# A change to a kernel

A Trainium2 kernel in Tile for eight cores. Each change is traced through the code before it is run; then its result is given, and at the end why.

## The inputs

From the reference program:

~~~python
kernel_name = 'mk_rec_standalone_d1_rec_r8_6adf0b'
_drawn_inputs = setup_float32
def setup_float32(seed: int=0):
    np.random.seed(seed)
    _w = jnp.asarray
    def _rec_inputs():
        import jax
        import jax.numpy as jnp
        _rk = jax.random.key(0)
        r_x = -0.000611745 + 1.00059 * jax.random.normal(jax.random.fold_in(_rk, 1), (512, 39, 64), jnp.float32)
        return r_x
    r_x = _rec_inputs()
    def _L0_rec_setup():
        import jax, jax.numpy as jnp
        import numpy as np
        B, M, D = (1024, 39, 64)
        H1, H2 = (128, 128)
        def _cin_forward(x, Ws):
            x0 = x
            h = x
            outs = []
            for W in Ws:
                h = jnp.einsum('bid,bjd,ijh->bhd', x0, h, W)
                outs.append(h)
            out = jnp.concatenate(outs, axis=1)
            return out.sum(axis=-1)
        key = jax.random.key(0)
        kx, k0, k1 = jax.random.split(key, 3)
        x = jax.random.normal(kx, (B, M, D), dtype=jnp.float32)
        W0 = jax.random.uniform(k0, (M, M, H1), minval=-0.05, maxval=0.05, dtype=jnp.float32)
        W1 = jax.random.uniform(k1, (M, H1, H2), minval=-0.05, maxval=0.05, dtype=jnp.float32)
        return {'x': x, 'W0': W0, 'W1': W1}
    _L0_rec_all = _L0_rec_setup()
    _L0_rec_in = {k: v for k, v in _L0_rec_all.items() if k in ('W0', 'W1')}
    del _L0_rec_all
    return {'r_x': r_x, 'L0_rec_W0': _L0_rec_in['W0'], 'L0_rec_W1': _L0_rec_in['W1']}
def setup_float32(seed=0):
    import zlib
    import numpy as np
    out = dict(_drawn_inputs(seed))
    spreads = {}
    factors = {}
    for name, (base, spread) in spreads.items():
        noise = np.random.default_rng([zlib.crc32(name.encode()), seed]).standard_normal(out[name].shape)
        drawn = base * np.exp(spread * noise) if base else spread * noise
        out[name] = jnp.asarray(drawn.astype(out[name].dtype))
    for name, factor in factors.items():
        out[name] = (out[name] * factor).astype(out[name].dtype)
    return out
def setup_inputs():
    return {k: jnp.asarray(v).astype(jnp.bfloat16) for k, v in setup_float32(0).items()}
~~~

## The kernel

This version passes the check below.

~~~python
import concourse.bass as bass
import concourse.tile as tile
from concourse import mybir
BF = mybir.dt.bfloat16
F32 = mybir.dt.float32
NB, M, D, H = 64, 39, 64, 128
XW = 60
NQ = 800
GT = 4
NG = 8
NS = 20
def input_shard_spec():
    return {"r_x": (("core_a", "core_b", "hbm"), None, None)}
def mkap(base, off, dims):
    return bass.AP(base.tensor, base.offset + off, [list(base.ap[0])] + [list(d) for d in dims])
ORDER = """
d:512 d:512 d:512 d:512 d:128 xm0:pe xe0:act p0.0:dve d:512 d:352 xm1:pe xe1:act p0.1:dve p0.2:dve p1.0:pool p0.3:dve d:512 d:512
d:512 T0.0:pe p0.4:dve wa0:pe te0.0:act T0.1:pe p1.1:dve wa2:pe we0:act te0.1:dve p1.2:pool wa1:pe we2:act T0.2:pe we1:act xm2:pe
te0.2:dve d:256 wt0:pe xe2:act p1.3:dve p1.4:dve p3.0:pool d:256 wt1:pe wv0:act T1.0:pe p2.0:dve wv1:act T1.1:pe p2.1:dve
te1.0:act T1.2:pe p2.2:dve xm3:pe p3.1:pool p2.3:dve G0.0:pe xe3:act p2.4:dve te1.1:act p5.0:dve T2.0:pe p3.2:dve te1.2:act
p5.1:dve T2.1:pe te2.0:act p3.3:dve T3.0:pe p5.2:pool G1.0:pe te2.1:dve te3.0:act p3.4:dve ge0:act stk:pool T2.2:pe T5.0:pe
ge1:act p5.3:dve T3.1:pe te2.2:act p4.0:dve xm4:pe p5.4:pool te5.0:act p4.1:dve T3.2:pe G2.0:pe xe4:dve te3.1:act p4.2:dve
p7.0:pool te3.2:dve T5.1:pe ge2:act p4.3:dve T4.0:pe te5.1:act p4.4:dve T5.2:pe G3.0:pe p6.0:pool te5.2:dve te4.0:act p7.1:dve
p7.2:dve T4.1:pe ge3:act p7.3:dve T4.2:pe T7.0:pe te4.1:act p6.1:dve G5.0:pe p7.4:pool te4.2:dve p6.2:dve te7.0.1:act te7.0.0:dve
W0:pe p6.3:pool ge5:dve T7.1:pe Wv0:act T6.0:pe te7.1.0:act S0:pe p6.4:dve G4.0:pe te7.1.1:act te6.0.0:dve so0:act te6.0.1:dve
T6.1:pe ge4:act T7.2:pe T6.2:pe te6.1.1:dve te6.1.0:act G7.0:pe te6.2:act G6.0:pe te7.2:act G7.1:pe G6.1:pe G7.2:pe G6.2:pe
ge7:dve ge6:act W1:pe Wv1:act S1:pe so1:act
"""
def emit_all(tc, tasks, dummy):
    with tc.manual_schedule(engines={mybir.EngineType.PE, mybir.EngineType.DVE, mybir.EngineType.Activation, mybir.EngineType.Pool}):
        for tok in ORDER.split():
            name, eng = tok.split(":")
            if name == "d":
                dummy(int(eng))
            else:
                tasks[name].emit(eng)
def kernel(tc, ins, outs):
    nc = tc.nc
    x, w0, w1 = ins["r_x"], ins["L0_rec_W0"], ins["L0_rec_W1"]
    out = outs[0]
    ALU = mybir.AluOpType
    COPY = mybir.ActivationFunctionType.Copy
    with (
        tc.sbuf_pool(name="const", bufs=1) as cp,
        tc.sbuf_pool(name="pp", bufs=6) as pp,
        tc.sbuf_pool(name="tp", bufs=4) as tp,
        tc.psum_pool(name="pst", bufs=3) as pst,
        tc.psum_pool(name="psg", bufs=1) as psg,
        tc.psum_pool(name="pss", bufs=1) as pss,
    ):
        xi = cp.tile([M, NB, D], BF, name="xi")
        wab = cp.tile([2 * M, M, H], BF, name="wab")
        w1s = cp.tile([H, M, H], BF, name="w1s")
        def xdma(eng, lo, hi):
            eng.dma_start(out=xi[:, lo:hi, :], in_=x[lo:hi, :, :].rearrange("b i d -> i b d"))
        xdma(nc.sync, 0, 8)
        xdma(nc.scalar, 8, 16)
        nc.sync.dma_start(out=wab[0:M, :, :], in_=w0[:, :, :])
        nc.sync.dma_start(out=wab[M:2 * M, 0:16, :], in_=w0[0:16, :, :].rearrange("a b h -> b a h"))
        nc.sync.dma_start(out=wab[M:2 * M, 16:39, :], in_=w0[16:39, :, :].rearrange("a b h -> b a h"))
        xdma(nc.sync, 16, 32)
        xdma(nc.sync, 32, 64)
        nc.sync.dma_start(out=w1s[:, :, :], in_=w1[:, :, :].rearrange("i j h -> j i h"))
        sel = cp.tile([2 * M, 58], BF, name="sel")
        nc.gpsimd.memset(sel[:], 0.0)
        for k in range(3):
            nc.gpsimd.affine_select(out=sel[:], in_=sel[:], pattern=[[1, 58]], compare_op=ALU.not_equal, fill=1.0, base=M * k - 19, channel_multiplier=-1)
        ident = cp.tile([128, 128], BF, name="ident")
        nc.gpsimd.memset(ident[:], 1.0)
        nc.gpsimd.affine_select(out=ident[:], in_=ident[:], pattern=[[1, 128]], compare_op=ALU.is_equal, fill=0.0, base=0, channel_multiplier=-1)
        stk = cp.tile([128, 128], BF, name="stk")
        dm = cp.tile([128, 512], BF, name="dm")
        nc.vector.memset(dm[:].bitcast(mybir.dt.uint32), 0)
        xl = cp.tile([128, 32, XW], BF, name="xl")
        nc.vector.memset(xl[:, :, 58:60], 1.0)
        wq = cp.tile([128, NQ], BF, name="wq")
        nc.vector.memset(wq[:, 640:800].bitcast(mybir.dt.uint32), 0)
        CS = [0, 128, 256, 384, 512, 640, 672]
        ws = cp.tile([128, 7, H], BF, name="ws")
        nc.vector.memset(ws[:, 6, :].bitcast(mybir.dt.uint32), 0)
        gsb = cp.tile([128, 40, NB], BF, name="gsb")
        def evac(eng, dst, src):
            if eng == "act":
                nc.scalar.activation(dst, src, COPY)
            else:
                nc.vector.tensor_copy(dst, src)
        def evc(n):
            return {"act": (61 + n) / 1200.0 + 0.02, "dve": (62 + n) / 960.0 + 0.02}
        tasks = []
        class Task:
            def __init__(self, name, engs, prio, deps, emit, at=0.0, takes=None, frees=()):
                self.name, self.engs, self.prio, self.deps, self.emit = name, engs, prio, [d for d in deps if d], emit
                self.at, self.takes, self.frees, self.end, self.eng = at, takes, frees, None, None
                tasks.append(self)
        st = {}
        SEM = 0.12
        def mkstk(eng):
            nc.gpsimd.memset(stk[:, 32:128], 0.0)
            for k in range(4):
                nc.gpsimd.tensor_copy(stk[32 * k:32 * k + 32, 0:32], ident[32 * k:32 * k + 32, 32 * k:32 * k + 32])
        tstk = Task("stk", {"pool": 0.75}, 4, [], mkstk)
        xev = {}
        for k, (t0, n, at) in enumerate(((0, 4, 11.15), (4, 4, 11.5), (8, 8, 15.3), (16, 8, 16.2), (24, 8, 16.2))):
            def mm(eng, t0=t0, n=n, k=k):
                ps = pss.tile([128, 8, 64], F32, name="ps_s")
                st["x", k] = ps
                for j in range(n):
                    t = t0 + j
                    nc.tensor.matmul(ps[:, j, 0:58], lhsT=xi[:, 2 * t:2 * t + 2, :].rearrange("p b d -> p (b d)"), rhs=sel[0:M, :], start=True, stop=True)
            def ev(eng, t0=t0, n=n, k=k):
                evac(eng, xl[:, t0:t0 + n, 0:58], st["x", k][:, 0:n, 0:58])
            g = t0 // 4
            m = Task(f"xm{k}", {"pe": 0.05 * n}, g - 3.0, [], mm, at=at, takes="pss")
            e = Task(f"xe{k}", evc(58 * n), g - 3.0, [m], ev, frees=("pss",))
            for t in range(t0, t0 + n):
                xev[t // 4] = e
        wadd = []
        wjobs = (((0, 1), "pst"), ((2, 3), "pst"), ((4,), "pss"))
        wm_b = []
        for k, (cs, pool) in enumerate(wjobs):
            def mb(eng, k=k, cs=cs, pool=pool):
                ps = st["w", k] = pst.tile([128, 2, 512], F32, name="ps_t") if pool == "pst" else pss.tile([128, 1, 512], F32, name="ps_s")
                for j, c in enumerate(cs):
                    for il in range(8 if c < 4 else 7):
                        i = 8 * c + il
                        nc.tensor.matmul(ps[:, j, 64 * il + i:64 * il + i + 20], lhsT=wab[:, i, :], rhs=sel[:, i:i + 20], start=True, stop=True)
            def ev(eng, k=k, cs=cs):
                ps, n, c0 = st["w", k], len(cs), cs[0]
                ni = 8 if c0 < 4 else 7
                o = 19 + 8 * c0
                evac(eng, mkap(wq[:], c0 * 160 + 8, [[160, n], [8, NS - 1], [1, ni]]), mkap(ps[:, 0, :], o - 1, [[520, n], [-1, NS - 1], [65, ni]]))
                d0, s0 = mkap(wq[:], c0 * 160, [[160, n], [1, ni]]), mkap(ps[:, 0, :], o, [[520, n], [65, ni]])
                if eng == "act":
                    nc.scalar.activation(d0, s0, COPY, scale=0.5)
                else:
                    nc.vector.tensor_scalar_mul(d0, s0, 0.5)
            n = len(cs)
            m2 = Task(f"wa{k}", {"pe": 0.21 * n}, -3, [], mb, at=13.65 if k == 0 else 14.9, takes=pool)
            c1, c2 = evc(152 * n), evc(8 * n)
            wadd.append(Task(f"we{k}", {e: c1[e] + c2[e] for e in c1}, -3, [m2], ev, frees=(pool,)))
        wt, wsv = [], []
        for k, (a, b) in enumerate(((0, 4), (4, 7))):
            def wtm(eng, k=k, a=a, b=b):
                ps = st["wt", k] = pst.tile([128, 2, 512], F32, name="ps_t")[:, 0, 0:256].bitcast(BF).rearrange("p (c h) -> p c h", c=4) if k == 0 else pss.tile([128, 4, 128], BF, name="ps_s")
                for c in range(a, b):
                    nc.tensor.transpose(ps[:, c - a, :], wq[:, CS[c]:CS[c] + 128], ident[:, :])
            def wse(eng, k=k, a=a, b=b):
                ps = st["wt", k]
                if k == 0:
                    evac(eng, ws[:, 0:4, :], ps[:, 0:4, :])
                else:
                    evac(eng, ws[:, 4:6, :], ps[:, 0:2, :])
                    evac(eng, ws[96:128, 6, :], ps[96:128, 2, :])
            pool = "pst" if k == 0 else "pss"
            m = Task(f"wt{k}", {"pe": 0.1 * (b - a)}, -3, wadd, wtm, takes=pool)
            wsv.append(Task(f"wv{k}", evc(512), -3, [m], wse, frees=(pool,)))
        BATCH = {g: 1 for g in range(NG)}
        pt = {}
        npend = {}
        for g0, n in BATCH.items():
            for k in range(5):
                def pr(eng, g0=g0, n=n, k=k):
                    if k == 0:
                        st["P", g0] = pp.tile([128, 4, NQ], BF, name="P")
                    xb = 19 + g0 * GT * XW + 8 * k
                    (nc.vector if eng == "dve" else nc.gpsimd).tensor_tensor(mkap(st["P", g0][:], 160 * k, [[NQ, n * GT], [8, NS], [1, 8]]),
                                            mkap(xl[:], xb, [[XW, n * GT], [0, NS], [1, 8]]),
                                            mkap(xl[:], xb, [[XW, n * GT], [-1, NS], [1, 8]]), ALU.mult)
                prev = pt.get((g0, k - 1))
                pt[g0, k] = Task(f"p{g0}.{k}", {"dve": (66 + n * GT * 80) / 960.0, "pool": 1.36}, g0 - 2.5, [xev[g0], xev[g0 + n - 1], prev], pr,
                                 takes="pp" if k == 0 else None)
        gev = {}
        for g in range(NG):
            g0 = max(k for k in BATCH if k <= g)
            te = []
            tms = []
            for part, (a, b) in enumerate(((0, 3), (3, 6), (6, 7))):
                pool = "pst"
                def tm(eng, g=g, g0=g0, a=a, b=b, part=part):
                    if part == 0:
                        st["T", g] = tp.tile([128, 7, 2, GT, 40], BF, name="T")
                    P = st["P", g0]
                    ps = pst.tile([128, 2, 512], F32, name="ps_t")
                    st["t", g, part] = ps
                    for t in range(GT):
                        for c in range(a, b):
                            for h in range(2):
                                o = (c - a) * 160 + t * 40
                                nc.tensor.matmul(ps[:, h, o:o + 40], lhsT=P[64 * h:64 * h + 64, (g - g0) * GT + t, CS[c]:CS[c] + 128],
                                                 rhs=xl[64 * h:64 * h + 64, g * GT + t, 19:59], start=True, stop=True)
                def tv(eng, g=g, a=a, b=b, part=part):
                    n = b - a
                    evac(eng, st["T", g][:, a:b, :, :, :].rearrange("p c h t i -> p h c (t i)"),
                         st["t", g, part][:, :, 0:160 * n].rearrange("p h (c f) -> p h c f", c=n))
                m = Task(f"T{g}.{part}", {"pe": 0.30 if part < 2 else 0.1}, g + part * 0.01, [pt[g0, 2 if part == 0 else 4], tms[-1] if tms else None], tm, at=13.65,
                         takes=pool, frees=(("pp",) if part == 2 and (g == NG - 1 or g + 1 in BATCH) else ()))
                tms.append(m)
                if g >= 6 and part < 2:
                    def tvh(eng, h, g=g, a=a, b=b, part=part):
                        n = b - a
                        evac(eng, st["T", g][:, a:b, h, :, :].rearrange("p c t i -> p c (t i)"),
                             st["t", g, part][:, h, 0:160 * n].rearrange("p (c f) -> p c f", c=n))
                    te.append([Task(f"te{g}.{part}.{h}", evc(160 * (b - a)), g + part * 0.01, [m], lambda eng, h=h, f=tvh: f(eng, h), frees=((pool, 0.5),)) for h in range(2)])
                else:
                    te.append([Task(f"te{g}.{part}", evc(320 * (b - a)), g + part * 0.01, [m], tv, frees=((pool, 1),))])
            def gm(eng, g=g, part=0):
                T = st["T", g]
                if part == 0:
                    st["G", g] = (psg.tile([128, 512], F32, name="ps_g") if g % 2 == 0 else pss.tile([128, 512], F32, name="ps_s"))[:, 0:320].rearrange("p (h t i) -> p h t i", h=2, t=GT)
                ps = st["G", g]
                for c in ((0, 1, 2), (3, 4, 5), (6,))[part]:
                    nc.tensor.matmul(ps[:, :, :, :].rearrange("p h t i -> p (h t i)"), lhsT=ws[:, c, :],
                                     rhs=T[:, c, :, :, :].rearrange("p h t i -> p (h t i)"), start=c == 0, stop=c == 6)
            def gv(eng, g=g):
                evac(eng, mkap(gsb[:], 8 * g, [[1, 2], [2, GT], [NB, 40]]), st["G", g][:, :, :, :])
            m = None
            gb = "psg" if g % 2 == 0 else "pss"
            if g < 6:
                m = Task(f"G{g}.0", {"pe": 1.155}, g + 1.2, te[0] + te[1] + te[2] + wsv, lambda eng, f=gm: [f(eng, part=p) for p in range(3)], takes=gb)
            else:
                for part in range(3):
                    m = Task(f"G{g}.{part}", {"pe": 0.165 if part == 2 else 0.495}, g + 1.2, te[part] + wsv + [m], lambda eng, p=part, f=gm: f(eng, part=p), takes=gb if part == 0 else None)
            gev[g] = Task(f"ge{g}", evc(320), g, [m], gv, frees=((gb, 1),))
        mine = [cp.tile([32, 256], BF, name=f"mine{k}") for k in range(2)]
        for hf in range(2):
            def om(eng, hf=hf):
                ps = st["o", hf] = pst.tile([128, 2, 512], F32, name="ps_t")
                for i in range(M):
                    q = i % 4
                    nc.tensor.matmul(ps[32 * q:32 * q + 32, 0, 0:128], lhsT=gsb[:, i, 32 * hf:32 * hf + 32], rhs=w1s[:, i, :],
                                     start=i < 4, stop=i >= M - 4, tile_position=(0, 32 * q))
                nc.tensor.matmul(ps[0:32, 1, 0:128], lhsT=gsb[:, M, 32 * hf:32 * hf + 32], rhs=ident[:, :], start=True, stop=True, tile_position=(0, 0))
            def ov(eng, hf=hf):
                st["op", hf] = cp.tile([128, 128], BF, name=f"op{hf}")
                evac(eng, st["op", hf][:, :], st["o", hf][:, 0, 0:128])
            def os(eng, hf=hf):
                ps, w = st["o", hf], 32 if hf else 128
                nc.tensor.matmul(ps[0:w, 1, 128:256], lhsT=stk[:, 0:w], rhs=st["op", hf][:, :], start=True, stop=True, tile_position=(0, 0))
            def oe(eng, hf=hf):
                evac(eng, mine[hf][:, :], st["o", hf][0:32, 1, 0:256])
            pr = 6.5 if hf == 0 else -5
            m = Task(f"W{hf}", {"pe": 0.75}, pr, [gev[g] for g in range(4 * hf, 4 * hf + 4)], om, at=23.5, takes="pst")
            v = Task(f"Wv{hf}", evc(128), pr, [m], ov)
            m2 = Task(f"S{hf}", {"pe": 0.2}, pr, [v, tstk], os)
            Task(f"so{hf}", evc(256), pr, [m2], oe, frees=("pst",))
        def dummy(n):
            nc.tensor.matmul(scr[:, 0:n], lhsT=dm[:, 0:128], rhs=dm[:, 0:n], start=True, stop=True)
        scr = psg.tile([128, 512], F32, name="ps_g")
        emit_all(tc, {t.name: t for t in tasks}, dummy)
        every = cp.tile([32, 2, 8, 256], BF, name="every")
        for hf in range(2):
            with tc.collective(replica_groups=[list(range(8))], shared_outs=[every[:, hf, :, :]], sems=1) as cc:
                (recv,) = cc.sems
                cc.remote_dma_broadcast_einops(every[:, hf, :, :], mine[hf][:], remote_sem=recv, repeat="R p f -> S p R f")
                cc.wait_inc(recv, 16, acquire=[every[:, hf, :, :]])
            nc.sync.dma_start(out=out[:, :].rearrange("(r h p) f -> h p r f", r=8, h=2)[hf], in_=every[:, hf, :, :])
~~~

## The check

Each version is built for the chip and then run in the instruction-level simulator with its race detector on. The run must end, and the outputs must be finite and agree with the reference within bounds. A version can fail by a data race, a semaphore race, a deadlock, NaN or inf, wrong values, a read of memory that it has not written, or a refusal by the build. The simulator fills memory that was never written with NaN and refuses most reads of bytes that still belong to an earlier tile. Tile gives a tile its slot at its first write; tiles of one tag take their slots in the order in which the code first writes them, while other ready work may be reordered; a deadlock over slots is found when the kernel is built. The race detector takes semaphore waits and drains, with what follows from them, as order. Queue order serves between TensorE's matmuls and transposes, except in the row-tile case below; on another engine it does not order a compute instruction's write after an earlier compute instruction's read, whatever the distance. It also counts as data races, when nothing orders them, two engines on one PSUM bank and 32-partition quadrant, reads included; two matmuls from different row tiles of one tiling mode into one bank and quadrant; and two Pool instructions in which different Q7 cores both read or both write the same 16 partitions, the cores being counted from each operand's start partition. A wait on an engine's compute instruction covers its earlier compute instructions. Most reads of SBUF or PSUM bytes last written under another tensor's name are refused, padding included.

## Change 1, to the kernel above

~~~diff
--- before.py
+++ after.py
@@ -18,8 +18,8 @@
 d:512 T0.0:pe p0.4:dve wa0:pe te0.0:act T0.1:pe p1.1:dve wa2:pe we0:act te0.1:dve p1.2:pool wa1:pe we2:act T0.2:pe we1:act xm2:pe
 te0.2:dve d:256 wt0:pe xe2:act p1.3:dve p1.4:dve p3.0:pool d:256 wt1:pe wv0:act T1.0:pe p2.0:dve wv1:act T1.1:pe p2.1:dve
 te1.0:act T1.2:pe p2.2:dve xm3:pe p3.1:pool p2.3:dve G0.0:pe xe3:act p2.4:dve te1.1:act p5.0:dve T2.0:pe p3.2:dve te1.2:act
-p5.1:dve T2.1:pe te2.0:act p3.3:dve T3.0:pe p5.2:pool G1.0:pe te2.1:dve te3.0:act p3.4:dve ge0:act stk:pool T2.2:pe T5.0:pe
-ge1:act p5.3:dve T3.1:pe te2.2:act p4.0:dve xm4:pe p5.4:pool te5.0:act p4.1:dve T3.2:pe G2.0:pe xe4:dve te3.1:act p4.2:dve
+p5.1:dve T2.1:pe te2.0:act p3.3:dve T3.0:pe p5.2:pool G1.0:pe te2.1:pool te3.0:act p3.4:dve ge0:act stk:pool T2.2:pe T5.0:pe
+ge1:pool p5.3:dve T3.1:pe te2.2:act p4.0:dve xm4:pe p5.4:pool te5.0:act p4.1:dve T3.2:pe G2.0:pe xe4:dve te3.1:act p4.2:dve
 p7.0:pool te3.2:dve T5.1:pe ge2:act p4.3:dve T4.0:pe te5.1:act p4.4:dve T5.2:pe G3.0:pe p6.0:pool te5.2:dve te4.0:act p7.1:dve
 p7.2:dve T4.1:pe ge3:act p7.3:dve T4.2:pe T7.0:pe te4.1:act p6.1:dve G5.0:pe p7.4:pool te4.2:dve p6.2:dve te7.0.1:act te7.0.0:dve
 W0:pe p6.3:pool ge5:dve T7.1:pe Wv0:act T6.0:pe te7.1.0:act S0:pe p6.4:dve G4.0:pe te7.1.1:act te6.0.0:dve so0:act te6.0.1:dve
@@ -82,6 +82,8 @@
         def evac(eng, dst, src):
             if eng == "act":
                 nc.scalar.activation(dst, src, COPY)
+            elif eng == "pool":
+                nc.gpsimd.tensor_copy(dst, src)
             else:
                 nc.vector.tensor_copy(dst, src)
         def evc(n):
~~~

### Trace

1. The diff, in order.
 - ORDER, first changed line: `te2.1:dve` becomes `te2.1:pool`. This is the evacuation of the `pst` tile of group 2, part 1, into `st["T", 2]`, chunks 3 to 5.
 - ORDER, second changed line: `ge1:act` becomes `ge1:pool`. This is the evacuation of `st["G", 1]`, a `pss` tile under the name `ps_s`, into `gsb`.
 - `evac`: a new branch for `eng == "pool"` that calls `nc.gpsimd.tensor_copy(dst, src)`.
 No tile, tag, shape, semaphore or index is changed.

2. Does the engine string reach `evac` unchanged? `emit_all` splits `te2.1:pool` into name and engine and calls `tasks[name].emit(eng)`. For g = 2 and part = 1 the test `g >= 6 and part < 2` is false, so the task `te2.1` is built with `tv`. `tv(eng)` calls `evac(eng, ...)`, and "pool" selects the new branch. The dictionary from `evc(320 * (b - a))` has only the keys "act" and "dve", but `emit` never looks it up, so no KeyError stops the trace. `EngineType.Pool` is in the `manual_schedule` set.

3. Operands of `te2.1` on Pool, with a = 3, b = 6 and n = 3. The destination is `T[:, 3:6, :, :, :]` rearranged to p, h, c, (t i): 128 × 2 × 3 × 160 BF in SBUF. The source is `st["t", 2, 1][:, :, 0:480]` rearranged to 128 × 2 × 3 × 160 F32. The shapes agree.
 Which memory holds the source? `tm` writes `ps = pst.tile([128, 2, 512], F32, name="ps_t")`, and `pst` is `tc.psum_pool(name="pst", bufs=3)`. It is 4096 bytes per partition, two banks of PSUM. Only TensorE could have filled it, by `nc.tensor.matmul(ps[:, h, o:o + 40], ...)`.
 The Trainium skill, in "PSUM — Partial Sum Buffer", states that GpSimd has neither a read nor a write port to PSUM, and that the back end's verifier fails any GpSimd operation with a PSUM operand. The new instruction is `nc.gpsimd.tensor_copy` with such a source.

4. Could the call be redirected to an engine that reaches PSUM? The engine choice belongs to `nc.any`; here `nc.gpsimd` is named explicitly. Nothing in the printed `evac` stages the data through SBUF, so the PSUM operand stays.

5. Operands of `ge1` on Pool. For g = 1, `g % 2 == 0` is false, so `st["G", 1]` is `pss.tile([128, 512], F32, name="ps_s")[:, 0:320]` viewed as p, h, t, i, that is 2 × 4 × 40. `pss` is a psum pool too. The destination `mkap(gsb[:], 8, [[1, 2], [2, 4], [64, 40]])` has the same counts and lies in SBUF; its highest element is 8 + 1 + 6 + 2496 = 2511, below 2560. Only the source is at fault, for the same reason as in step 3.

6. Did the passing code already give Pool anything in PSUM? The Pool tokens there are p*.k and stk. `pr` reads `xl` and writes `st["P", g0]`, both SBUF. `mkstk` touches `stk` and `ident`, both SBUF. The memsets and selects work on `sel`, `ident` and `stk`. So no Pool instruction had a PSUM operand before, and the two new copies are the first.

7. Would slots fail sooner? The `pst` tile of T2.1 is released after its reader `te2.1`, which is still emitted at the same place, before `T2.2:pe`. Pool order around it is `p5.2`, `te2.1`, `stk`, then `ge1`. `p5.2` needs the slot of P5, whose first write came in `p5.0:dve`; this does not depend on `te2.1`. `te2.1` needs T2.1 on TensorE, emitted earlier. `ge1` needs G1.0, emitted earlier, and G1.0 depends on groups of T1, which were already evacuated. Every dependency points back in ORDER, so no slot cycle appears.

8. Would a race come first? The semaphores follow the tile accesses, so each copy waits for its matmuls, and the later `pss` and `pst` tiles wait on the copy. The neighbours `p5.2` and `stk` on Pool write other SBUF tiles. Nothing here precedes the operand rule, which is met before any simulated run.

9. Weighing. The PSUM sources of the two Pool copies are certain on every schedule, and the first is `te2.1`. The remaining places close: dispatch, shapes, bounds, slots and order. The forecast is that the kernel is refused at build, because GpSimd is asked to read PSUM.

Verdict before the run: the build refuses it (chance of passing: 2 in 100).

### Result

The version was refused by the build.

~~~text
ValueError: I-503 (InstTensorCopy): ins[0], tensor 'ps_t_441', is in PSUM, which the Pool engine (nc.gpsimd) cannot read or write, and the compiler refuses it. Issue this instruction on nc.vector or nc.scalar, or give it a tensor in SBUF
~~~

## Why change 1 failed

Another version passed the same check. Against the failing version (the hunks that bear on the fault; one other is left out):

~~~diff
--- before.py
+++ after.py
@@ -18,13 +18,13 @@
 d:512 T0.0:pe p0.4:dve wa0:pe te0.0:act T0.1:pe p1.1:dve wa2:pe we0:act te0.1:dve p1.2:pool wa1:pe we2:act T0.2:pe we1:act xm2:pe
 te0.2:dve d:256 wt0:pe xe2:act p1.3:dve p1.4:dve p3.0:pool d:256 wt1:pe wv0:act T1.0:pe p2.0:dve wv1:act T1.1:pe p2.1:dve
 te1.0:act T1.2:pe p2.2:dve xm3:pe p3.1:pool p2.3:dve G0.0:pe xe3:act p2.4:dve te1.1:act p5.0:dve T2.0:pe p3.2:dve te1.2:act
-p5.1:dve T2.1:pe te2.0:act p3.3:dve T3.0:pe p5.2:pool G1.0:pe te2.1:pool te3.0:act p3.4:dve ge0:act stk:pool T2.2:pe T5.0:pe
-ge1:pool p5.3:dve T3.1:pe te2.2:act p4.0:dve xm4:pe p5.4:pool te5.0:act p4.1:dve T3.2:pe G2.0:pe xe4:dve te3.1:act p4.2:dve
+p5.1:dve T2.1:pe te2.0:act p3.3:dve T3.0:pe p5.2:pool G1.0:pe te2.1:dve te3.0:act p3.4:dve ge0:act stk:pool T2.2:pe T5.0:pe
+ge1:act p5.3:dve T3.1:pe te2.2:act p4.0:dve xm4:pe p5.4:pool te5.0:act p4.1:dve T3.2:pe G2.0:pe xe4:dve te3.1:act p4.2:dve
 p7.0:pool te3.2:dve T5.1:pe ge2:act p4.3:dve T4.0:pe te5.1:act p4.4:dve T5.2:pe G3.0:pe p6.0:pool te5.2:dve te4.0:act p7.1:dve
 p7.2:dve T4.1:pe ge3:act p7.3:dve T4.2:pe T7.0:pe te4.1:act p6.1:dve G5.0:pe p7.4:pool te4.2:dve p6.2:dve te7.0.1:act te7.0.0:dve
-W0:pe p6.3:pool ge5:dve T7.1:pe Wv0:act T6.0:pe te7.1.0:act S0:pe p6.4:dve G4.0:pe te7.1.1:act te6.0.0:dve so0:act te6.0.1:dve
+W0:pe p6.3:pool ge5:dve T7.1:pe Wv0:act sa0:act T6.0:pe te7.1.0:act S0:pe p6.4:dve G4.0:pe te7.1.1:act te6.0.0:dve so0:act te6.0.1:dve
 T6.1:pe ge4:act T7.2:pe T6.2:pe te6.1.1:dve te6.1.0:act G7.0:pe te6.2:act G6.0:pe te7.2:act G7.1:pe G6.1:pe G7.2:pe G6.2:pe
-ge7:dve ge6:act W1:pe Wv1:act S1:pe so1:act
+ge7:dve ge6:act W1:pe Wv1:act sa1:dve S1:pe so1:act
 """
 def emit_all(tc, tasks, dummy):
     with tc.manual_schedule(engines={mybir.EngineType.PE, mybir.EngineType.DVE, mybir.EngineType.Activation, mybir.EngineType.Pool}):
@@ -82,8 +82,6 @@
         def evac(eng, dst, src):
             if eng == "act":
                 nc.scalar.activation(dst, src, COPY)
-            elif eng == "pool":
-                nc.gpsimd.tensor_copy(dst, src)
             else:
                 nc.vector.tensor_copy(dst, src)
         def evc(n):
~~~

The message objects to `ins[0]` of I-503, an InstTensorCopy on Pool whose source `ps_t_441` is in PSUM. The new branch `nc.gpsimd.tensor_copy(dst, src)` in `evac` makes such a copy wherever the token of an evacuation says pool. The changed ORDER does so twice. `te2.1:pool` runs `tv` with `st["t", 2, 1][:, :, 0:480]`, taken from `pst.tile([128, 2, 512], F32, name="ps_t")` in a `tc.psum_pool`. `ge1:pool` runs `gv` on `st["G", 1]`, a `pss` tile named `ps_s`. The name `ps_t` identifies `te2.1`. It comes first in ORDER and is the only Pool copy from a `ps_t` tile; `ge1` would break the same rule, but no run shows that.

The deciding rule is stated by the message and by the Trainium skill's "PSUM — Partial Sum Buffer": GpSimd can neither read nor write PSUM. The code supplies only the memory and the engine.

The repair restores `te2.1:dve` and `ge1:act` and deletes the pool branch. VectorE and ScalarE may read PSUM, so this cures the fault. Restoring the two tokens is what removes both operands; the deleted branch would then have no caller among the tokens.

On a chip. The build refuses this version, so no program exists and nothing reaches a chip.

The trace in hindsight. Step 3 decided it, by following `te2.1` to a `psum_pool` source under an explicit `nc.gpsimd` call. Step 3 also has one false statement: "Only TensorE could have filled it". VectorE and ScalarE can write PSUM too; what the code shows is that `tm` fills this tile by matmul. The conclusion does not depend on it.

The recount holds elsewhere: 4096 bytes and two banks, 3 × 160 = 480 columns, and 8 + 1 + 6 + 2496 = 2511 below 2560. The result settles that the refusal precedes any simulated run. The slot and ordering arguments of steps 7 and 8 were not run with these tokens. Step 5's second fault, `ge1`, is absent from the passing version, which puts it back on act.

To carry over. When a change moves a copy to `nc.gpsimd`, by a schedule token or a new dispatch branch, trace every operand back to its pool and check that none lies in PSUM.
